# State-space scan block with gated MLP and quantized low-rank linear layer

A Trainium2 kernel in raw Bass, and a series of changes to it. Each change is traced through the code, then its result is given.

The kernel works on token chunks of 128, grouped into strips of 512, and gives each engine its own instruction stream inside one `nc.Block`. Scalar writes the high part of each split weight or activation, Vector writes the low part, and `product` on the PE sums three high and low products into a PSUM bank. The sync engine loads inputs and transposes the part pairs by DMA, while Pool does normalisation scalars and other side work. Every order across engines comes from explicit semaphores: `s_` counts rise by 16 per DMA, and `e_` counts rise by 1 at a time. A prologue on Scalar, Vector and the PE fills the pipeline for the first strip before the chunk loop begins.

## The inputs

The reference program's inputs, by name, type and shape:

~~~text
L0_attn_hidden_states: float32 [1, 2048, 512]
L0_attn_w_in: float32 [1284, 512]
L0_attn_conv_w: float32 [768, 4]
L0_attn_conv_b: float32 [768]
L0_attn_A_log: float32 [4]
L0_attn_D: float32 [4]
L0_attn_dt_bias: float32 [4]
L0_attn_w_out: float32 [512, 512]
L0_attn_ln1_w: float32 [512]
L0_attn_ln2_w: float32 [512]
L0_attn_gate_w: float32 [1792, 512]
L0_attn_up_w: float32 [1792, 512]
L0_attn_down_w: float32 [512, 1792]
L0_ffn_qweight: int32 [512, 512]
L0_ffn_scales: float32 [512, 8]
L0_ffn_zeros: float32 [512, 8]
L0_ffn_lora_A: float32 [16, 512]
L0_ffn_lora_B: float32 [512, 16]
L0_ffn_bias: float32 [512]
~~~

## The kernel

This version passes the check below. Parts that the changes do not touch are left out, as marked.

~~~python
import itertools
from contextlib import ExitStack
import concourse.bass as bass
from concourse import mybir
ALU = mybir.AluOpType
ACT = mybir.ActivationFunctionType
F32 = mybir.dt.float32
F16 = mybir.dt.float16
BF16 = mybir.dt.bfloat16
I32 = mybir.dt.int32
AX_X = mybir.AxisListType.X
P = 128
EPS = 1e-5
ACT_SCALE = 2.0 ** 10
DOWN = ACT_SCALE ** -2
GATED_SCALE = 2.0 ** -54
W_TOP = 14
TINY = 2.0 ** -90
MASKED = -1e30
GROUP = 64
N_WARM = 9
K_CS = 80
N_SP = 16
PARTS = ((0, 0), (0, 1), (1, 0))
def build(nc, x_in, w_in_t, conv_w, conv_b, a_log, d_skip, dt_bias, w_out_t, ln1_w, ln2_w,
          gate_t, up_t, down_t, q_t, scales_t, zeros_t, lora_a, lora_b_t, bias, out):
    T, DM = x_in.shape
    KB = DM // P
    NPROJ = w_in_t.shape[1]
    H = a_log.shape[1]
    DI = w_out_t.shape[0]
    CONV = conv_w.shape[0]
    CB = CONV // P
    NTAP = conv_w.shape[1]
    ZB = DI // P
    INTER = gate_t.shape[1]
    RANK = lora_a.shape[0]
    ST = 512
    NS = T // ST
    CH = ST // P
    NCH = T // P
    PAIR = 2 * P
    NP = INTER // PAIR
    NC = 4
    assert ZB == H == KB == 4 and CB == 2 + H and NTAP == 4 and INTER % PAIR == 0
    LORA_SCALE = 1.0 / RANK
    ctx = ExitStack()
    with ctx:
        def sb(name, shape, dt=F32):
            return ctx.enter_context(nc.sbuf_tensor(name, shape, dt))
        def sem(name):
            return ctx.enter_context(nc.semaphore(name))
# ... lines 53 to 88 left out
        S = sb("S", [P, 2, H, P])
# ... lines 90 to 95 left out
        NG = zeros_t.shape[0]
        R_LORA = 32
# ... lines 98 to 151 left out
        NT = CH * H
# ... lines 153 to 159 left out
        PS = ctx.enter_context(nc.psum_tensor("PS", [P, 8, 512], F32))
        B_P = (0, 1, 2)
        B_TA, B_TB, B_G, B_CS, B_YT, B_SS = range(2, 8)
        W_IN_PIECES = (slice(DI, DI + 2 * P), slice(DI + 2 * P, NPROJ), slice(0, DI))
        W_BANKS = ((4, 5), (6, 7))
        B_MAX = 6
        MAX_AT = (0, 2 * P)
        SLOTS = ((0, 1, 2), (3, 4), (5, 6, 7), (8, 9))
        NPL = CB + ZB
        DT_AT, COL_AT, ROW_AT = 2 * P, 2 * P + 32, 3 * P
        ORDERS = ((0, 1, 2, 4, 5, 3, 6, 7), tuple(range(2 * NS)))
        EARLY_GU = 4
        def order_of(p):
            return ORDERS[min(p, 1)]
        def hn_of(c):
            return (h2n if c < CH and c % 2 else hn)[:, :]
        def hn_parts(c):
            return ((hn_p, n0_p, h2n_p, hn_p)[c] if c < CH else hn_p)[:, :, :]
        def bank(b):
            return PS[:, b, :]
        def heads(b):
            return PS[:, b, :].rearrange("p (h q) -> p h q", h=H)
        def chunk_of(t, c):
            return t[:, bass.ds(c, 1), :].rearrange("p o n -> p (o n)")
        def tokens_of(t, c):
            return t[:, :, :, bass.ds(c * P, P)]
        s_x = [sem(f"s_x{j}") for j in range(CH)]
        s_q = [sem(f"s_q{k}") for k in range(KB)]; s_la = sem("s_la"); s_small = sem("s_small"); s_hb = sem("s_hb"); s_ln1 = sem("s_ln1"); s_alog = sem("s_alog")
        s_win = [sem(f"s_win{k}") for k in range(KB)]; s_wout = sem("s_wout"); s_raw = sem("s_raw")
        s_o = [sem(f"s_o{k}") for k in range(NC)]
        s_n0T = sem("s_n0T"); s_hT = sem("s_hT"); s_h1 = [sem(f"s_h1{c}") for c in range(CH)]; s_h2T = sem("s_h2T")
        s_cT = [sem(f"s_cT{k}") for k in range(NC)]
        e_const = sem("e_const"); e_parts = sem("e_parts")
        e_max = sem("e_max"); e_maxT = sem("e_maxT"); e_max1 = sem("e_max1"); e_all = sem("e_all"); e_wsum = sem("e_wsum"); e_scale = sem("e_scale"); e_whi = sem("e_whi"); e_wlo = sem("e_wlo"); e_small = sem("e_small"); e_fhi = sem("e_fhi"); e_flo = sem("e_flo")
        e_id = sem("e_id"); e_zero = sem("e_zero"); e_wzero = sem("e_wzero"); e_szero = sem("e_szero"); e_zs = sem("e_zs")
        e_aexp = sem("e_aexp"); e_sel = sem("e_sel"); e_wf = sem("e_wf"); e_dve = sem("e_dve"); e_pool = sem("e_pool")
        e_x_bn, e_x_var, e_x_rstd, e_x_scale, e_x_bias, e_n0_hi, e_n0_lo, e_n0_tr = (
            sem(n) for n in "e_x_bn e_x_var e_x_rstd e_x_scale e_x_bias e_n0_hi e_n0_lo e_n0_tr".split())
        e_n0T, e_ffn, e_x1, e_x1_bn, e_x1_var, e_rms1, e_hn_scale = (
            sem(n) for n in "e_n0T e_ffn e_x1 e_x1_bn e_x1_var e_rms1 e_hn_scale".split())
        e_hn_hi, e_hn_lo, e_proj, e_conv, e_hist = (
            sem(n) for n in "e_hn_hi e_hn_lo e_proj e_conv e_hist".split())
        e_tapx, e_taps, e_tanh, e_xbc, e_tanh_z, e_sz, e_dt_mm, e_spx = (
            sem(n) for n in "e_tapx e_taps e_tanh e_xbc e_tanh_z e_sz e_dt_mm e_spx".split())
        e_sp_neg, e_sp_exp, e_dA, e_cs_col, e_xB_tr, e_xB_T, e_cs, e_masked = (
            sem(n) for n in "e_sp_neg e_sp_exp e_dA e_cs_col e_xB_tr e_xB_T e_cs e_masked".split())
        e_Ld, e_wv, e_ecs, e_G, e_S, e_SD, e_cs_cut, e_cs_b = (
            sem(n) for n in "e_Ld e_wv e_ecs e_G e_S e_SD e_cs_cut e_cs_b".split())
        e_Cdec, e_xds, e_Y, e_y, e_dstate, e_state, e_n1, e_wo = (
            sem(n) for n in "e_Cdec e_xds e_Y e_y e_dstate e_state e_n1 e_wo".split())
        e_x2, e_ssq, e_ms, e_rms2, e_h2_hi, e_h2_lo = (
            sem(n) for n in "e_x2 e_ssq e_ms e_rms2 e_h2_hi e_h2_lo".split())
        e_h2T, e_xres, e_ncs, e_gu, e_tanh_g, e_silu_g, e_gated, e_gated_hi = (
            sem(n) for n in "e_h2T e_xres e_ncs e_gu e_tanh_g e_silu_g e_gated e_gated_hi".split())
        e_gated_lo, e_down, e_acc, e_w_gu0, e_w_gu1d, e_w_hi, e_fold, e_wmax = (
            sem(n) for n in "e_gated_lo e_down e_acc e_w_gu0 e_w_gu1d e_w_hi e_fold e_wmax".split())
        e_wmax_all, e_scx, e_wscale, e_dsx, e_descale, e_c_var, e_c_rstd, e_c_scale = (
            sem(n) for n in "e_wmax_all e_scx e_wscale e_dsx e_descale e_c_var e_c_rstd e_c_scale".split())
        e_cn_hi, e_cn_lo, e_cffn, e_c_bias, e_out, e_c_bn = (
            sem(n) for n in "e_cn_hi e_cn_lo e_cffn e_c_bias e_out e_c_bn".split())
        PLAN = {}
        freed = {B_P[0]: (e_x1, 3), B_P[1]: (e_x1, 4), B_P[2]: (e_n0T, 4)}
        turn = itertools.cycle((B_P[2], B_P[0], B_P[1]))
        def put(key, done, b=None):
            b = next(turn) if b is None else b
            PLAN[key] = b, freed[b]
            freed[b] = done
        def put_proj(i, q):
            put(("proj", i, q), (e_conv, i * CB + q + 1) if q < CB else (e_sz, i * ZB + q - CB + 1))
# ... lines 229 to 245 left out
        def gu_bank(p, n, g):
            return PLAN["gu", n, g][0] if p == 0 and n < EARLY_GU else 2 * (n % 2) + g
        block = ctx.enter_context(nc.Block())
        @block.sync
        def _(sp_):
            def load_x(c, j):
                sp_.dma_start(x_t[:, j, :], x_in[bass.ds(c * P, P), :]).then_inc(s_x[j], 16)
# ... lines 253 to 268 left out
            def load_pair(p):
# ... lines 270 to 272 left out
                sp_.dma_start(raw_d[:, :, :], down_t[cols, :].rearrange("(b p) n -> p b n", p=P)).then_inc(s_raw, 16)
            def across(dst, src, done):
                out_ = dst.rearrange("p a k t -> p (a k) t")
                sp_.dma_start_transpose(out_, src.rearrange("p a n -> p (a n)")).then_inc(done, 16)
            def t0(c):
                sp_.wait_ge(e_n0_lo, c - CH + 1)
                sp_.wait_ge(e_ffn, c - 1)
                across(nT[c % 2], n0_p[:, :, :], s_n0T)
            def t1(c):
                sp_.wait_ge(e_hn_lo, c + 1)
                across(tokens_of(h2, c), hn_parts(c), s_h1[c] if c < CH else s_hT)
            def t2(c):
                sp_.wait_ge(e_h2_lo, c + 1)
                sp_.wait_ge(e_proj, (c // CH + 1) * NPL)
                across(tokens_of(h2, c), h2n_p[:, :, :], s_h2T)
            def next_x(c):
                if c + CH < NCH:
                    sp_.wait_ge(e_x1, c + 1)
                    load_x(c + CH, c % CH)
            load_pair(0)
# ... lines 293 to 332 left out
            def chain(ins):
                n_self[0] += 1
                ins.then_inc(e_pool, 1)
                po.wait_ge(e_pool, n_self[0])
            def rsqrt(dst, src):
                return po.tensor_tensor(dst, src, mhalf[:, 0:src.shape[-1]], ALU.pow)
            def shift(dst, r, mean):
                return po.tensor_scalar(dst, r, mean, -1.0, ALU.mult, ALU.mult)
# ... lines 341 to 345 left out
            def xb(c, j):
                po.wait_ge(e_n0_hi, c + 1)
                po.tensor_tensor(x_t[:, j, :], x_t[:, j, :], hb[:, :], ALU.add).then_inc(e_x_bias, 1)
# ... lines 349 to 359 left out
            def scan_d(c, j):
                po.wait_ge(e_S, c + 1)
                po.tensor_tensor(S[:, j % 2, :, :], S[:, j % 2, :, :], d_diag[:, :, :], ALU.add).then_inc(e_SD, 1)
# ... lines 363 to 369 left out
            def pair_max(p):
                po.wait_ge(e_wmax, p + 1)
                po.partition_all_reduce(mxa3[:, :], mx3[:, :], P, bass.bass_isa.ReduceOp.max).then_inc(e_wmax_all, 1)
# ... lines 373 to 457 left out
            def c_bias(c):
                po.wait_ge(e_cn_hi, c + 1)
                po.tensor_tensor(chunk_of(xs, c), chunk_of(xs, c), hb[:, :], ALU.add).then_inc(e_c_bias, 1)
# ... lines 461 to 464 left out
                if c + NC < NCH:
                    c_norm(c + NC, c % NC)
        @block.scalar
        def _(ac):
            def hi0(c, j):
                ac.wait_ge(e_x_scale, c + 1)
                if 0 < c <= CH:
                    ac.wait_ge(e_n0_tr, c)
                if c == CH:
                    ac.wait_ge(s_h1[1], 16)
                elif c > CH:
                    ac.wait_ge(s_n0T, (c - CH) * 16)
                for dst in ((n0[:, :],) if c < CH else (n0[:, :], n0_p[:, 0, :])):
                    last = ac.activation(dst, x_t[:, j, :], ACT.Identity, scale=r0[:, c:c + 1], bias=b0[:, c:c + 1])
                last.then_inc(e_n0_hi, 1)
            def tc0(c):
                ac.wait_ge(e_n0_tr, c + 1)
                if c - 1 > 0:
                    ac.wait_ge(e_ffn, c - 1)
                ac.activation(nT32[c % 2].rearrange("p k t -> p (k t)"), bank(B_TA), ACT.Copy).then_inc(e_n0T, 1)
            def hi1(c, j):
                ac.wait_ge(e_hn_scale, c + 1)
                if c > CH:
                    ac.wait_ge(s_hT, (c - CH) * 16)
                elif c == CH:
                    ac.wait_ge(s_h1[CH - 1], 16)
                elif c == CH - 1:
                    ac.wait_ge(s_h1[0], 16)
                if 2 <= c < CH:
                    ac.wait_ge(e_hn_lo, c - 1)
                for dst in (hn_of(c), hn_parts(c)[:, 0, :]):
                    last = ac.activation(dst, chunk_of(xs, c), ACT.Identity, scale=r1[:, c, 1:2], bias=b1[:, c, 1:2])
                last.then_inc(e_hn_hi, 1)
            def hi2(c, j):
                ac.wait_ge(e_rms2, c + 1)
                if c > 0:
                    ac.wait_ge(s_h2T, c * 16)
                ac.activation(h2n_p[:, 0, :], x2[:, j % 2, :], ACT.Copy, scale=r2[:, c:c + 1]).then_inc(e_h2_hi, 1)
            def renorm(c):
                if c > 0:
                    ac.wait_ge(e_x2, c)
                ac.activation(n1[:, :], chunk_of(xs, c), ACT.Identity, scale=r1[:, c, 0:1], bias=b1[:, c, 0:1]).then_inc(e_n1, 1)
            def square(c, j):
                ac.wait_ge(e_x2, c + 1)
                ac.activation(junk[:, :], x2[:, j % 2, :], ACT.Square, accum_out=ssq[:, c:c + 1]).then_inc(e_ssq, 1)
            def scan1(c, j):
                s = j % 2
                ac.wait_ge(e_xB_tr, c + 1)
                if c - 1 > 0:
                    ac.wait_ge(e_dstate, c - 1)
                ac.activation(tm[:, s, :, :], PS[:, B_TB, 0:2 * P].rearrange("p (a t) -> p a t", a=2), ACT.Copy).then_inc(e_xB_T, 1)
            def scan_ecs(c, j):
                ac.wait_ge(e_cs, c + 1)
# ... lines 518 to 544 left out
            def conv(i, b):
                w = b % 2
                src = bank(PLAN["proj", i, b][0])
                ac.wait_ge(e_proj, i * NPL + b + 1)
                if i * CB + (b - 1) > 0:
                    ac.wait_ge(e_taps, i * CB + (b - 1))
                if i > 0:
                    ac.wait_ge(e_hist, i * CB + (b + 1 - CB))
                ac.activation(pre[:, w, 0:NTAP - 1], hist[:, b, :], ACT.Copy)
                ac.activation(pre[:, w, NTAP - 1:], src, ACT.Copy)
                last = ac.activation(xbc[i % 2][:, b, :], src, ACT.Identity, scale=cw[:, b, NTAP - 1:NTAP], bias=cb[:, b:b + 1])
                last.then_inc(e_conv, 1)
                ac.wait_ge(e_conv, i * CB + (b + 1))
                ac.activation(hist[:, b, :], pre[:, w, ST:], ACT.Copy).then_inc(e_hist, 1)
            def tanh(i, b):
                if i * CB + b > 0:
                    ac.wait_ge(e_xbc, i * CB + b)
                ac.wait_ge(e_taps, i * CB + (b + 1))
                ac.activation(th[:, 0, :], xbc[i % 2][:, b, :], ACT.Tanh).then_inc(e_tanh, 1)
            def tanh_z(i, h):
                if i * ZB + h > 0:
                    ac.wait_ge(e_sz, i * ZB + h)
                ac.wait_ge(e_proj, i * NPL + CB + h + 1)
                ac.activation(th[:, 1, :], bank(PLAN["proj", i, CB + h][0]), ACT.Tanh, scale=d_ih[:, :]).then_inc(e_tanh_z, 1)
            def sp_exp(i):
                ac.wait_ge(e_sp_neg, i + 1)
                ac.activation(sp[:, 2, :], sp[:, 1, :], ACT.Exp).then_inc(e_sp_exp, 1)
# ... lines 572 to 576 left out
            def slot_b(i, q):
                if q < CB:
                    tanh(i, q)
            def w_in_hi(piece):
                for k in range(KB):
                    last = ac.activation(w_in[0][:, k, piece], raw_in[:, k, piece], ACT.Copy, scale=lsw[:, k:k + 1])
                last.then_inc(e_whi, 1)
            def step(c):
                i, j = divmod(c, CH)
# ... lines 586 to 609 left out
                if i + 1 < NS:
                    slot_a(i + 1, SLOTS[j][0])
                    slot_b(i + 1, SLOTS[j][0])
                    if j == 0:
                        sp_exp(i + 1)
                else:
                    gate(0, j)
                square(c, j)
                if i + 1 < NS:
                    slot_a(i + 1, SLOTS[j][1])
                if c == 2 * CH + 2:
                    cut_a(0)
                if c == 2 * CH + 3:
                    cut_b(0)
            def prologue():
                hi0(4, 0)
                for k in range(KB):
                    ac.activation(w_ffn[0][:, k, :], wf[:, k, :], ACT.Copy, scale=sw[:, 0:1]).then_inc(e_fhi, 1)
                ac.wait_ge(e_small, 1)
                conv(0, 0)
                hi0(5, 1)
                conv(0, 1)
                w_in_hi(W_IN_PIECES[2])
                sp_exp(0)
                tanh(0, 0)
                conv(0, 2)
                tanh(0, 1)
                hi1(4, 0)
                hi0(6, 2)
                conv(0, 3)
                tanh(0, 2)
                conv(0, 4)
                tanh(0, 3)
                hi1(5, 1)
                hi0(7, 3)
                conv(0, 5)
                tanh(0, 4)
                tanh_z(0, 0)
                tanh(0, 5)
                hi1(6, 2)
                hi0(8, 0)
                tanh_z(0, 1)
                tanh_z(0, 2)
                scan_ecs(0, 0)
                scan1(0, 0)
                hi1(7, 3)
                tanh_z(0, 3)
                scan_decay(0, 0)
                scan2(0, 0)
            def w_in_sum(k):
                ac.wait_ge(s_win[k], 16)
                ac.activation(stage[:, :].bitcast(BF16)[:, k * NPROJ:(k + 1) * NPROJ], raw_in[:, k, :], ACT.Abs, accum_out=mxk[:, k:k + 1]).then_inc(e_wsum, 1)
            ac.wait_ge(e_wzero, 2)
            ac.dma_start(sc[0:NG, :], scales_t).then_inc(s_la, 16)
# ... lines 664 to 680 left out
            tc0(3)
            hi1(0, 0)
            w_in_sum(2)
            hi1(1, 1)
            w_in_sum(3)
            hi1(2, 2)
            hi1(3, 3)
            ac.wait_ge(e_scale, 2)
            w_in_hi(W_IN_PIECES[0])
            w_in_hi(W_IN_PIECES[1])
            def cut_b(p):
                if p > 0:
                    ac.wait_ge(e_gu, p * (2 * NS))
                    ac.wait_ge(e_down, p * (NS * CH))
                hi_gu(1)
                ac.activation(w_dn[0], raw_d[:, :, :], ACT.Copy, scale=sw3[:, 2:3]).then_inc(e_w_hi, 1)
            def gate(p, n):
                s = p * (2 * NS) + n
                k = order_of(p)[n]
                ac.wait_ge(e_gu, s + 1)
                ac.wait_ge(e_descale, p + 1)
                ac.activation(gt[:, n % 2, :], bank(gu_bank(p, n, 0)), ACT.Tanh, scale=dgh[:, :]).then_inc(e_tanh_g, 1)
                ac.wait_ge(e_gated, s + 1)
                if k >= NS:
# ... lines 705 to 708 left out
                    dst = mB[0][:, i % 2, :]
                else:
                    dst = mA[0][:, k, :]
                ac.activation(dst, gp[:, n % 2, :], ACT.Copy).then_inc(e_gated_hi, 1)
            prologue()
            for c in range(NCH):
# ... lines 715 to 735 left out
        def _(ve):
            n_self = [0]
            def chain(ins):
                n_self[0] += 1
                ins.then_inc(e_dve, 1)
                ve.wait_ge(e_dve, n_self[0])
            def link(ins, s, count):
                ins.then_inc(s, 1)
                ve.wait_ge(s, count)
# ... lines 745 to 764 left out
            def prep0(c, j):
                ve.wait_ge(s_x[j], (c * 1 + (CH - j)) * (16 // CH))
                stats(x_t[:, j, :], mv0[:, c, :], st6[:, 0, :], e_x_bn, c * 2, e_x_var)
# ... lines 768 to 771 left out
            def ffn_weight(k):
# ... lines 773 to 775 left out
                chain(ve.scalar_tensor_tensor(wf[:, k, :], bank(s_), LORA_SCALE, q_raw[:, k, :], ALU.mult, ALU.mult))
                ve.scalar_tensor_tensor(wf[:, k, :], bank(z), LORA_SCALE, wf[:, k, :], ALU.mult, ALU.add).then_inc(e_wf, 1)
            def ffn_max():
                ve.wait_ge(e_wf, KB)
                for k in range(KB):
                    chain(ve.tensor_reduce(mxf[:, k:k + 1], wf[:, k, :], AX_X, ALU.max, apply_absolute_value=True))
                ve.tensor_reduce(mx[:, 0:1], mxf[:, :], AX_X, ALU.max).then_inc(e_max, 1)
            def max_row(n):
                ve.wait_ge(e_maxT, n + 1)
                ve.tensor_reduce(mx1[:, n:n + 1], PS[0:1, B_MAX, MAX_AT[n]:MAX_AT[n] + P], AX_X, ALU.max).then_inc(e_max1, 1)
            def max_all(n):
                ve.wait_ge(e_all, n + 1)
                chain(ve.tensor_copy(mxa[:, n:n + 1], PS[:, B_MAX, MAX_AT[n] + P:MAX_AT[n] + P + 1]))
            def ffn_scale():
# ... lines 790 to 792 left out
                chain(ve.tensor_scalar(d_f[:, :], pw[:, 0:1], 0.5 * 2.0 ** -W_TOP / ACT_SCALE, None, ALU.mult))
            def ffn_lo():
                for k in range(KB):
                    ve.wait_ge(e_fhi, k + 1)
                    ve.scalar_tensor_tensor(w_ffn[1][:, k, :], wf[:, k, :], sw[:, 0:1], w_ffn[0][:, k, :],
                                            ALU.mult, ALU.subtract).then_inc(e_flo, 1)
            def w_in_bound():
                ve.wait_ge(s_ln1, 16)
                ve.wait_ge(e_wsum, KB)
                chain(ve.tensor_tensor(mxk[:, :], mxk[:, :], ln1[:, :], ALU.mult))
                ve.tensor_reduce(mx[:, 1:2], mxk[:, :], AX_X, ALU.max, apply_absolute_value=True).then_inc(e_max, 1)
            def w_in_scale():
                max_all(1)
                power_of_two(pw[:, 1:2], sw[:, 1:2], mxa[:, 1:2], chain)
                chain(ve.tensor_scalar(lsw[:, :], ln1[:, :], sw[:, 1:2], None, ALU.mult))
                ve.sem_inc(e_scale, 1)
            def small_scales():
                chain(ve.tensor_scalar(d_i[:, :], pw[:, 1:2], 2.0 ** -W_TOP / ACT_SCALE, None, ALU.mult))
                chain(ve.tensor_scalar(d_ih[:, :], d_i[:, :], 0.5, None, ALU.mult))
                ve.wait_ge(s_small, 16 * 5)
                chain(ve.tensor_scalar(cw[:, :, :], cw[:, :, :], d_ih[:, :], None, ALU.mult))
                chain(ve.tensor_scalar(cb[:, :], cb[:, :], 0.5, None, ALU.mult))
                ve.wait_ge(e_aexp, 1)
                chain(ve.tensor_scalar(a_all[:, :].rearrange("p (c h) -> p c h", c=CH),
                                       a_neg[:, :].unsqueeze(1).broadcast_to([P, CH, H]), -1.0, None, ALU.mult))
                ve.sem_inc(e_small, 1)
            def w_in_lo(n):
                ve.wait_ge(e_whi, n + 1)
                piece = W_IN_PIECES[n]
                for k in range(KB):
                    last = ve.scalar_tensor_tensor(w_in[1][:, k, piece], raw_in[:, k, piece], lsw[:, k:k + 1], w_in[0][:, k, piece],
                                                   ALU.mult, ALU.subtract)
                last.then_inc(e_wlo, 1)
            def lo(pair_, src):
                return ve.tensor_tensor(pair_[:, 1, :], src, pair_[:, 0, :], ALU.subtract)
            def lo0(c, j):
                ve.wait_ge(e_n0_hi, c + 1)
                lo(n0_p, n0[:, :]).then_inc(e_n0_lo, 1)
            def lo1(c, j):
                ve.wait_ge(e_hn_hi, c + 1)
                lo(hn_parts(c), hn_of(c)).then_inc(e_hn_lo, 1)
            def lo2(c):
                ve.wait_ge(e_h2_hi, c + 1)
                ve.scalar_tensor_tensor(h2n_p[:, 1, :], x2[:, c % 2, :], r2[:, c:c + 1], h2n_p[:, 0, :],
                                        ALU.mult, ALU.subtract).then_inc(e_h2_lo, 1)
            def x1_stats(c, j, b):
                ve.wait_ge(e_ffn, c + 1)
                ve.wait_ge(e_x_bias, c + 1)
                link(ve.scalar_tensor_tensor(chunk_of(xs, c), bank(b), 0.5 / ACT_SCALE if c < CH else d_f[:, :], x_t[:, j, :], ALU.mult, ALU.add),
                     e_x1, c + 1)
                stats(chunk_of(xs, c), mv1[:, c, :], st6[:, 1, :], e_x1_bn, c * 2, e_x1_var)
            def cut_decay(i, k):
                base = i * 3
                rows = PS[:, B_TB, ROW_AT:ROW_AT + P]
                if k == 0:
                    ve.wait_ge(e_cs_col, i + 1)
                    ve.tensor_copy(cs_b[0:K_CS, :], rows[0:K_CS]).then_inc(e_cs_cut, 1)
                    ve.tensor_scalar(ncs[:, i % 2, :], PS[:, B_TB, COL_AT:COL_AT + NT], -1.0, None, ALU.mult).then_inc(e_ncs, 1)
                elif k == 1:
                    ve.wait_ge(e_cs_cut, base + 1)
# ... lines 853 to 894 left out
            def taps(i, b, beside=None):
                w = b % 2
                ve.wait_ge(e_conv, i * CB + (b + 1))
                base = (i * CB + b) * 2
                for k in range(NTAP - 1):
                    if k > 0:
                        ve.wait_ge(e_tapx, base + k)
                    ins = ve.scalar_tensor_tensor(xbc[i % 2][:, b, :], pre[:, w, k:k + ST], cw[:, b, k:k + 1], xbc[i % 2][:, b, :],
                                                  ALU.mult, ALU.add)
                    ins.then_inc(e_tapx if k < NTAP - 2 else e_taps, 1)
                    if beside is not None:
                        softplus(i, beside + k)
            def silu(i, b):
                ve.wait_ge(e_tanh, i * CB + (b + 1))
                ve.scalar_tensor_tensor(xbc[i % 2][:, b, :], th[:, 0, :], 1.0, xbc[i % 2][:, b, :], ALU.add, ALU.mult).then_inc(e_xbc, 1)
            def silu_z(i, h):
                ve.wait_ge(e_tanh_z, i * ZB + (h + 1))
                ve.scalar_tensor_tensor(szs[i % 2][:, h, :], th[:, 1, :], 1.0, bank(PLAN["proj", i, CB + h][0]), ALU.add, ALU.mult).then_inc(e_sz, 1)
# ... lines 913 to 918 left out
            def maxima_gu():
                for g in range(2):
                    ve.tensor_reduce(mx3[:, g:g + 1], raw_gu[:, g, :, :], mybir.AxisListType.XY, ALU.max, apply_absolute_value=True)
            def maximum_d():
                ve.tensor_reduce(mx3[:, 2:3], raw_d[:, :, :], mybir.AxisListType.XY, ALU.max, apply_absolute_value=True).then_inc(e_wmax, 1)
            def scales(p):
                n = [0]
                def lk(ins):
                    n[0] += 1
                    link(ins, e_scx, p * 4 + n[0])
# ... lines 929 to 938 left out
            def cut_a(p):
                ve.wait_ge(e_w_hi, p * 2 + 1)
                lo_gu(0).then_inc(e_w_gu0, 1)
            def cut_b(p):
                ve.wait_ge(e_w_hi, p * 2 + 2)
                lo_gu(1).then_inc(e_w_gu1d, 1)
                ve.scalar_tensor_tensor(w_dn[1].rearrange("p b n -> p (b n)"), raw_d[:, :, :].rearrange("p b n -> p (b n)"), sw3[:, 2:3],
                                        w_dn[0].rearrange("p b n -> p (b n)"), ALU.mult, ALU.subtract).then_inc(e_w_gu1d, 1)
            def softplus(i, k):
                base = i * N_SP
                v, m, u, s1, s2, q = (sp[:, n, :] for n in range(6))
                def rep(t):
                    return t[:, :].unsqueeze(1).broadcast_to([P, CH, H])
                def four(t):
                    return t.rearrange("p (c h) -> p c h", c=CH)
                if k == 0:
                    ve.wait_ge(e_dt_mm, i + 1)
                    ve.scalar_tensor_tensor(four(v), four(PS[:, B_TB, DT_AT:DT_AT + NT]), d_i[:, :], rep(dtb), ALU.mult, ALU.add).then_inc(e_spx, 1)
                elif k == 1:
                    ve.wait_ge(e_spx, base + 1)
                    ve.tensor_scalar(m, v, -1.0, None, ALU.mult).then_inc(e_spx, 1)
                elif k == 2:
                    ve.wait_ge(e_spx, base + 2)
                    ve.tensor_tensor(m, m, v, ALU.min).then_inc(e_sp_neg, 1)
                elif k == 3:
                    ve.wait_ge(e_sp_exp, i + 1)
                    ve.tensor_scalar(s1, u, 2.0, None, ALU.add).then_inc(e_spx, 1)
                elif k == 4:
                    ve.wait_ge(e_spx, base + 3)
                    ve.reciprocal(s2, s1).then_inc(e_spx, 1)
                elif k == 5:
                    ve.wait_ge(e_spx, base + 4)
                    ve.tensor_tensor(s1, u, s2, ALU.mult).then_inc(e_spx, 1)
                elif k == 6:
                    ve.wait_ge(e_spx, base + 5)
                    ve.tensor_tensor(s2, s1, s1, ALU.mult).then_inc(e_spx, 1)
                elif k == 7:
                    ve.wait_ge(e_spx, base + 6)
                    ve.tensor_scalar(q, s2, 1.0 / 15, None, ALU.mult).then_inc(e_spx, 1)
                elif k < 14:
                    ve.wait_ge(e_spx, base + (k - 1))
                    ve.scalar_tensor_tensor(q, q, 1.0 / (13 - 2 * (k - 8)), s2, ALU.add, ALU.mult).then_inc(e_spx, 1)
                elif k == 14:
                    ve.wait_ge(e_spx, base + 13)
                    ve.scalar_tensor_tensor(q, q, 1.0, s1, ALU.add, ALU.mult).then_inc(e_spx, 1)
                elif k == 15:
                    ve.tensor_scalar(v, v, 0.0, None, ALU.max).then_inc(e_spx, 1)
                elif k == 16:
                    ve.wait_ge(e_spx, base + 15)
                    ve.scalar_tensor_tensor(dt[:, i % 2, :], q, 2.0, v, ALU.mult, ALU.add).then_inc(e_spx, 1)
                else:
                    ve.wait_ge(e_spx, base + N_SP)
                    ve.tensor_tensor(dA[:, :, 0:NT], *(t.unsqueeze(1).broadcast_to([P, 3, NT]) for t in (dt[:, i % 2, :], a_all[:, :])),
                                     ALU.mult).then_inc(e_dA, 1)
            def slot_a(i, q, beside=None):
                if q < CB:
                    taps(i, q, beside)
                else:
                    silu_z(i, q - CB)
            def slot_b(i, q):
                if q < CB:
                    silu(i, q)
            def prologue():
                lo0(4, 0)
                ffn_lo()
                prep0(5, 1)
                taps(0, 0)
                lo0(5, 1)
                softplus(0, 0)
                softplus(0, 1)
                softplus(0, 2)
                taps(0, 1)
                silu(0, 0)
                w_in_lo(2)
                x1_stats(4, 0, PLAN["f", 4][0])
                prep0(6, 2)
                taps(0, 2, 3)
                silu(0, 1)
                lo1(4, 0)
                lo0(6, 2)
                taps(0, 3, 6)
                silu(0, 2)
                x1_stats(5, 1, PLAN["f", 5][0])
                prep0(7, 3)
                taps(0, 4, 9)
                silu(0, 3)
                lo1(5, 1)
                lo0(7, 3)
                taps(0, 5, 12)
                softplus(0, 15)
                softplus(0, 16)
                softplus(0, 17)
                silu(0, 4)
                x1_stats(6, 2, PLAN["f", 6][0])
                prep0(8, 0)
                silu_z(0, 0)
                silu(0, 5)
                lo1(6, 2)
                lo0(8, 0)
                silu_z(0, 1)
                cut_decay(0, 0)
                cut_decay(0, 1)
                cut_decay(0, 2)
                cut_decay(0, 3)
                silu_z(0, 2)
                x1_stats(7, 3, PLAN["f", 7][0])
                prep0(9, 1)
                silu_z(0, 3)
                lo1(7, 3)
                weights(0, 0)
                scan1(0, 0)
# ... lines 1050 to 1128 left out
            x1_stats(2, 2, B_P[0])
            lo1(1, 1)
            w_in_bound()
            clear()
            x1_stats(3, 3, B_P[1])
            max_row(1)
            lo1(2, 2)
            w_in_scale()
            lo1(3, 3)
            prep0(4, 0)
            w_in_lo(0)
            small_scales()
            w_in_lo(1)
            def descale(p):
                back = 2.0 ** -W_TOP / ACT_SCALE
                ve.tensor_scalar(dgh[:, :], pw3[:, 0:1], 0.5 * back, None, ALU.mult)
                link(ve.tensor_scalar(d_tmp[:, :], pw3[:, 0:1], pw3[:, 1:2], pw3[:, 2:3], ALU.mult, ALU.mult), e_dsx, p + 1)
                ve.tensor_scalar(d_d[:, :], d_tmp[:, :], 0.5 * back * back / GATED_SCALE * 2.0 ** -W_TOP, None, ALU.mult).then_inc(e_descale, 1)
            def gate_up(p, n):
                s = p * (2 * NS) + n
                w = n % 2
                ve.wait_ge(e_tanh_g, s + 1)
                link(ve.scalar_tensor_tensor(gt[:, w, :], gt[:, w, :], 1.0, bank(gu_bank(p, n, 0)), ALU.add, ALU.mult), e_silu_g, s + 1)
                ve.scalar_tensor_tensor(gp[:, w, :], gt[:, w, :], GATED_SCALE, bank(gu_bank(p, n, 1)), ALU.mult, ALU.mult).then_inc(e_gated, 1)
            def gate_lo(p, n):
                k = order_of(p)[n]
                ve.wait_ge(e_gated_hi, p * (2 * NS) + n + 1)
                hi, lo_ = (mB[0][:, k % 2, :], mB[1][:, k % 2, :]) if k >= NS else (mA[0][:, k, :], mA[1][:, k, :])
                ve.tensor_tensor(lo_, gp[:, n % 2, :], hi, ALU.subtract).then_inc(e_gated_lo, 1)
            prologue()
# ... lines 1159 to 1195 left out
            def c_stats(c, k):
                stats(chunk_of(xs, c), mvC[:, c, :], st6[:, k % 2, :], e_c_bn, c * 2, e_c_var)
            def c_lo(c, k):
                ve.wait_ge(e_cn_hi, c + 1)
                lo(c_np[k], c_n[k]).then_inc(e_cn_lo, 1)
# ... lines 1201 to 1206 left out
            def c_begin():
                ve.wait_ge(e_acc, (NP - 1) * NCH + CH)
                for c in range(NC):
                    c_stats(c, c)
# ... lines 1211 to 1221 left out
        def _(pe):
            def product(out_, lhs, rhs, n_k, first=True, last=True):
                todo = [(k, a, b) for k in range(n_k) for a, b in PARTS]
                for n, (k, a, b) in enumerate(todo):
                    ins = pe.matmul(out_, lhs(a, b, k), rhs(a, b, k), start=first and n == 0, stop=last and n == len(todo) - 1)
                return ins
# ... lines 1228 to 1236 left out
            def f(c):
                b, freed = PLAN["f", c]
                if c == CH:
                    pe.wait_ge(e_flo, KB)
                pe.wait_ge(s_n0T, (c - CH + 1) * 16)
                pe.wait_ge(*freed)
                product(bank(b), lambda a, b, k: nT[c % 2][:, a, k, :], lambda a, b, k: w_ffn[b][:, k, :], KB).then_inc(e_ffn, 1)
            def proj(i, q):
                b, freed = PLAN["proj", i, q]
                at = DI + q * P if q < CB else (q - CB) * P
                tokens = slice(i * ST, (i + 1) * ST)
                if q == 0:
                    if i == 0:
                        for c in range(CH):
                            pe.wait_ge(s_h1[c], 16)
                        pe.wait_ge(e_wlo, 1)
                    else:
                        pe.wait_ge(s_hT, i * CH * 16)
                if i == 0 and q == CB:
                    pe.wait_ge(e_wlo, 3)
                pe.wait_ge(*freed)
                product(bank(b), lambda a, b, k: w_in[b][:, k, at:at + P], lambda a, b, k: h2T[a][:, k, tokens], KB).then_inc(e_proj, 1)
            def steps(i):
                if i == 0:
                    pe.wait_ge(e_wlo, 2)
                else:
                    pe.wait_ge(e_xB_T, (i - 1) * CH + 2)
                for j in range(CH):
                    last = product(PS[:, B_TB, DT_AT + j * H:DT_AT + (j + 1) * H],
                                   lambda a, b, k: h2T[a][:, k, (i * CH + j) * P:(i * CH + j + 1) * P],
                                   lambda a, b, k: w_in[b][:, k, NPROJ - H:NPROJ], KB)
                last.then_inc(e_dt_mm, 1)
            def csm(i):
                pe.wait_ge(e_dA, i + 1)
                if i > 0:
                    pe.wait_ge(e_xB_T, (i - 1) * CH + 4)
                pe.matmul(PS[:, B_TB, COL_AT:COL_AT + NT], tri[:, :], dA[:, 0, 0:NT], start=True, stop=True)
                pe.matmul(PS[0:K_CS, B_TB, ROW_AT:ROW_AT + P], dA[:, :, :].rearrange("p r n -> p (r n)")[:, 0:K_CS], tri[:, :],
                          start=True, stop=True).then_inc(e_cs_col, 1)
            def s1(c):
                i, j = divmod(c, CH)
# ... lines 1278 to 1285 left out
                if c > 0:
                    pe.wait_ge(e_xB_T, c)
                if j == 2 and i + 1 < NS:
                    pe.wait_ge(e_spx, (i + 1) * N_SP + 1)
                for n in range(2):
                    last = pe.transpose(PS[:, B_TB, n * P:(n + 1) * P], xbc[i % 2][:, n, cols], ident[:, :])
                last.then_inc(e_xB_tr, 1)
            def decay_rows(b, j, alone):
# ... lines 1294 to 1302 left out
            def s1_bc(c):
                i, j = divmod(c, CH)
                cols = slice(j * P, (j + 1) * P)
                if j == 0:
                    pe.wait_ge(e_xbc, (i + 1) * CB)
                if c > 0:
                    pe.wait_ge(e_S, c)
                pe.matmul(heads(B_G), xbc[i % 2][:, 1, cols], xbc[i % 2][:, 2:CB, cols], start=True, stop=True).then_inc(e_G, 1)
            def s2_diag(c, j):
                s = j % 2
                pe.wait_ge(e_SD, c + 1)
                pe.wait_ge(e_xB_T, c + 1)
                if c > 0:
                    pe.wait_ge(e_y, c)
# ... lines 1317 to 1336 left out
                    pe.wait_ge(s_wout, 16)
                pe.wait_ge(e_y, c + 1)
                pe.wait_ge(*freed)
                for h in range(H):
                    last = pe.matmul(bank(b), y[:, h, (c % CH) * P:(c % CH + 1) * P], w_out[:, h, :], start=h == 0, stop=h == H - 1)
                last.then_inc(e_wo, 1)
            def prologue():
                proj(0, 0)
                proj(0, 1)
                steps(0)
                f(4)
                proj(0, 2)
                proj(0, 3)
                f(5)
                proj(0, 4)
                proj(0, 5)
                f(6)
                proj(0, 6)
                proj(0, 7)
                csm(0)
                f(7)
                proj(0, 8)
                s1(0)
                proj(0, 9)
                s1_bc(0)
                s1_mask(0)
            def step(c):
# ... lines 1364 to 1369 left out
                s2_diag(c, j)
                s2_state(c, j)
                if c + 1 < NCH:
                    s1_mask(c + 1)
                s2_inner(c, j)
                if c + 1 < NCH:
                    s1_bc(c + 1)
                if i + 1 < NS:
                    proj(i + 1, SLOTS[j][0])
                    if j == 0:
                        steps(i + 1)
                    if j == 2:
                        csm(i + 1)
                else:
                    gate_up(0, j)
                w(c)
                if i + 1 < NS:
                    for q in SLOTS[j][1:]:
                        proj(i + 1, q)
            def keep_warm(n):
                for _ in range(n):
                    pe.matmul(bank(B_SS), junk[:, 0:P], junk[:, :], start=True, stop=True)
            def first_t0(c):
# ... lines 1393 to 1395 left out
                for k in range(KB):
                    last = pe.transpose(PS[:, B_TA, k * P:(k + 1) * P], n0[:, k * P:(k + 1) * P], ident[:, :])
                last.then_inc(e_n0_tr, 1)
            def first_f(c):
# ... lines 1400 to 1407 left out
            def max_turn(n):
                pe.wait_ge(e_max, n + 1)
                pe.transpose(PS[0:1, B_MAX, MAX_AT[n]:MAX_AT[n] + P], mx[:, n:n + 1], ident[:, :]).then_inc(e_maxT, 1)
            def max_spread(n):
                pe.wait_ge(e_max1, n + 1)
                pe.matmul(PS[:, B_MAX, MAX_AT[n] + P:MAX_AT[n] + P + 1], tri[0:1, :], mx1[0:1, n:n + 1], start=True, stop=True).then_inc(e_all, 1)
            pe.wait_ge(e_zero, 1)
            keep_warm(N_WARM)
# ... lines 1416 to 1438 left out
            def gate_up(p, n):
# ... lines 1440 to 1446 left out
                if p == 0 and x == 0:
                    pe.wait_ge(s_h2T, (k + 1) * CH * 16)
                if p == 0 and n < EARLY_GU:
                    for g in range(2):
# ... lines 1451 to 1455 left out
                if p == 0 and n == EARLY_GU + 1:
                    pe.wait_ge(e_x2, NCH)
                    pe.wait_ge(e_xB_T, NCH)
                for g in range(2):
                    last = product(bank(gu_bank(p, n, g)), lambda a, b, kb: w_gu[b][:, g, kb, x * P:(x + 1) * P],
# ... lines 1461 to 1464 left out
            def down(p, i):
# ... lines 1466 to 1468 left out
                for t in range(CH):
# ... lines 1470 to 1473 left out
                    product(bank(4 + t), lambda a, b, kb: (mA[a][:, i, cols] if kb == 0 else mB[a][:, i % 2, cols]),
                            lambda a, b, kb: w_dn[b][:, kb, :], 2).then_inc(e_down, 1)
            def pair(p):
                for n in range(EARLY_GU if p == 0 else 0, NS + 2):
# ... lines 1478 to 1485 left out
            def c_f(c, k):
                pe.wait_ge(s_cT[k], (c // NC + 1) * 16)
                if c >= NC:
                    pe.wait_ge(e_out, c - NC + 1)
                product(bank(k), lambda a, b, kb: cT[k][:, a, kb, :], lambda a, b, kb: w_ffn[b][:, kb, :], KB).then_inc(e_cffn, 1)
            for p in range(NP):
                pair(p)
# ... lines 1493 to 1495 left out
def kernel(L0_attn_hidden_states, L0_attn_w_in, L0_attn_conv_w, L0_attn_conv_b, L0_attn_A_log, L0_attn_D,
# ... lines 1497 to 1502 left out
    def columns(v):
        return np.asarray(v).reshape(-1, P).T
# ... lines 1505 to 1527 left out
    args = {n: nc.dram_tensor(n, a.shape, mybir.dt.from_np(a.dtype), kind="ExternalInput").ap() for n, a in arrays.items()}
    out = nc.dram_tensor("out", arrays["x_in"].shape, F32, kind="ExternalOutput").ap()
# ... lines 1530 to 1533 left out
~~~

## The check

Each version is built for the chip and then run in the instruction-level simulator with its race detector on. The run must end, and the outputs must be finite and agree with the reference within bounds. A version can fail by a data race (a PSUM bank conflict among them), a semaphore race, a deadlock, NaN or inf, wrong values, a read of memory that it has not written, or a refusal by the build. The simulator fills memory that was never written with NaN and refuses most reads of bytes that still belong to an earlier tile.

## Change 1, to the kernel above

~~~diff
--- before.py
+++ after.py
@@ -280,7 +280,7 @@
                 across(nT[c % 2], n0_p[:, :, :], s_n0T)
             def t1(c):
                 sp_.wait_ge(e_hn_lo, c + 1)
-                across(tokens_of(h2, c), hn_parts(c), s_h1[c] if c < CH else s_hT)
+                across(tokens_of(h2, c), hn_parts(c), s_hT)
             def t2(c):
                 sp_.wait_ge(e_h2_lo, c + 1)
                 sp_.wait_ge(e_proj, (c // CH + 1) * NPL)
@@ -471,7 +471,7 @@
                 if 0 < c <= CH:
                     ac.wait_ge(e_n0_tr, c)
                 if c == CH:
-                    ac.wait_ge(s_h1[1], 16)
+                    ac.wait_ge(s_hT, 2 * 16)
                 elif c > CH:
                     ac.wait_ge(s_n0T, (c - CH) * 16)
                 for dst in ((n0[:, :],) if c < CH else (n0[:, :], n0_p[:, 0, :])):
~~~

The change makes every transpose of `t1` increment `s_hT`, and `hi0` at `c == CH` waits for `s_hT` at 32 in place of `s_h1[1]` at 16. Two things are to be checked: whether every wait on `s_h1` in `hi1` and `proj` has an increment that meets it, and whether each threshold on `s_hT` proves that the transposes it stands for have landed.

The one printed place that raised `s_h1` was the last argument of `across` in `t1`, which now names `s_hT` for every chunk. `hi1` still waits for `s_h1[0]` at chunk 3 and `s_h1[CH - 1]` at chunk 4, and `proj(0, 0)` waits for all four. Those counts stay 0. Scalar issues `hi1(3, 3)` before its prologue and stops at `ac.wait_ge(s_h1[0], 16)`. `e_hn_hi` therefore stays at 3, and Vector stops in `lo1(3, 3)`, which waits for 4. `prep0(4, 0)` is queued behind it. `e_hn_lo` stays at 3, so `t1(3)` waits for 4, and the PE stops in `proj(0, 0)`. No step left can raise `s_h1`, so the engines deadlock.

The thresholds are a second fault. `t1(0)`, `t1(1)` and `t1(2)` wait only for `e_hn_lo` at 1, 2 and 3 and can be in flight together, so `s_hT` at 32 does not show that `t1(1)` has left `n0_p`. That wait stands in `hi0(4, 0)`, behind the stopped `hi1(3, 3)`, and is never reached.

Verdict: it deadlocks.

Result: the version deadlocked.

~~~text
DeadlockException: Deadlock detected!
simulate(): machine quiescent with 27 timeline(s) still parked — deadlock:
  core 0 I-2267: parked on SemWait { wait: SyncWait { sync_type: semaphore, id: 172, ant_name: Some("e_hn_hi"), wait_mode: sem_ge_imm, wait_value: Some(4), wait_reg: None }, receive_overhead_ns: 7 }
  core 0 I-2269: parked on DeviceAcquire { device: Engine { engine: DVE, component: WAIT_STAGE }, role: OTHER, parts: DeviceParts { mask: 65535, mode: 0 } }
  core 0 I-2271: parked on DeviceAcquire { device: Engine { engine: DVE, component: WAIT_STAGE }, role: OTHER, parts: DeviceParts { mask: 65535, mode: 0 } }
  core 0 I-2273: parked on DeviceAcquire { device: Engine { engine: DVE, component: WAIT_STAGE }, role: OTHER, parts: DeviceParts { mask: 65535, mode: 0 } }
[cut]
~~~

## Change 2, to the kernel above

~~~diff
--- before.py
+++ after.py
@@ -190,7 +190,7 @@
         s_n0T = sem("s_n0T"); s_hT = sem("s_hT"); s_h1 = [sem(f"s_h1{c}") for c in range(CH)]; s_h2T = sem("s_h2T")
         s_cT = [sem(f"s_cT{k}") for k in range(NC)]
         e_const = sem("e_const"); e_parts = sem("e_parts")
-        e_max = sem("e_max"); e_maxT = sem("e_maxT"); e_max1 = sem("e_max1"); e_all = sem("e_all"); e_wsum = sem("e_wsum"); e_scale = sem("e_scale"); e_whi = sem("e_whi"); e_wlo = sem("e_wlo"); e_small = sem("e_small"); e_fhi = sem("e_fhi"); e_flo = sem("e_flo")
+        e_max = sem("e_max"); e_maxT = sem("e_maxT"); e_max1 = sem("e_max1"); e_all = sem("e_all"); e_wsum = sem("e_wsum"); e_scale = sem("e_scale"); e_whi = sem("e_whi"); e_wlo = sem("e_wlo"); e_fhi = sem("e_fhi"); e_flo = sem("e_flo")
         e_id = sem("e_id"); e_zero = sem("e_zero"); e_wzero = sem("e_wzero"); e_szero = sem("e_szero"); e_zs = sem("e_zs")
         e_aexp = sem("e_aexp"); e_sel = sem("e_sel"); e_wf = sem("e_wf"); e_dve = sem("e_dve"); e_pool = sem("e_pool")
         e_x_bn, e_x_var, e_x_rstd, e_x_scale, e_x_bias, e_n0_hi, e_n0_lo, e_n0_tr = (
@@ -623,9 +623,6 @@
                     cut_b(0)
             def prologue():
                 hi0(4, 0)
-                for k in range(KB):
-                    ac.activation(w_ffn[0][:, k, :], wf[:, k, :], ACT.Copy, scale=sw[:, 0:1]).then_inc(e_fhi, 1)
-                ac.wait_ge(e_small, 1)
                 conv(0, 0)
                 hi0(5, 1)
                 conv(0, 1)
@@ -687,7 +684,10 @@
             hi1(3, 3)
             ac.wait_ge(e_scale, 2)
             w_in_hi(W_IN_PIECES[0])
+            for k in range(KB):
+                ac.activation(w_ffn[0][:, k, :], wf[:, k, :], ACT.Copy, scale=sw[:, 0:1]).then_inc(e_fhi, 1)
             w_in_hi(W_IN_PIECES[1])
+            w_in_hi(W_IN_PIECES[2])
             def cut_b(p):
                 if p > 0:
                     ac.wait_ge(e_gu, p * (2 * NS))
@@ -815,7 +815,6 @@
                 ve.wait_ge(e_aexp, 1)
                 chain(ve.tensor_scalar(a_all[:, :].rearrange("p (c h) -> p c h", c=CH),
                                        a_neg[:, :].unsqueeze(1).broadcast_to([P, CH, H]), -1.0, None, ALU.mult))
-                ve.sem_inc(e_small, 1)
             def w_in_lo(n):
                 ve.wait_ge(e_whi, n + 1)
                 piece = W_IN_PIECES[n]
@@ -1000,16 +999,14 @@
                     silu(i, q)
             def prologue():
                 lo0(4, 0)
-                ffn_lo()
                 prep0(5, 1)
                 taps(0, 0)
-                lo0(5, 1)
                 softplus(0, 0)
                 softplus(0, 1)
                 softplus(0, 2)
+                lo0(5, 1)
                 taps(0, 1)
                 silu(0, 0)
-                w_in_lo(2)
                 x1_stats(4, 0, PLAN["f", 4][0])
                 prep0(6, 2)
                 taps(0, 2, 3)
@@ -1135,10 +1132,12 @@
             lo1(2, 2)
             w_in_scale()
             lo1(3, 3)
+            small_scales()
+            w_in_lo(0)
+            ffn_lo()
             prep0(4, 0)
-            w_in_lo(0)
-            small_scales()
             w_in_lo(1)
+            w_in_lo(2)
             def descale(p):
                 back = 2.0 ** -W_TOP / ACT_SCALE
                 ve.tensor_scalar(dgh[:, :], pw3[:, 0:1], 0.5 * back, None, ALU.mult)
@@ -1256,16 +1255,16 @@
                     pe.wait_ge(e_wlo, 3)
                 pe.wait_ge(*freed)
                 product(bank(b), lambda a, b, k: w_in[b][:, k, at:at + P], lambda a, b, k: h2T[a][:, k, tokens], KB).then_inc(e_proj, 1)
-            def steps(i):
-                if i == 0:
-                    pe.wait_ge(e_wlo, 2)
-                else:
-                    pe.wait_ge(e_xB_T, (i - 1) * CH + 2)
-                for j in range(CH):
-                    last = product(PS[:, B_TB, DT_AT + j * H:DT_AT + (j + 1) * H],
-                                   lambda a, b, k: h2T[a][:, k, (i * CH + j) * P:(i * CH + j + 1) * P],
-                                   lambda a, b, k: w_in[b][:, k, NPROJ - H:NPROJ], KB)
-                last.then_inc(e_dt_mm, 1)
+                if q == 0:
+                    if i == 0:
+                        pe.wait_ge(e_wlo, 2)
+                    else:
+                        pe.wait_ge(e_xB_T, (i - 1) * CH + 2)
+                    for j in range(CH):
+                        last = product(PS[:, B_TB, DT_AT + j * H:DT_AT + (j + 1) * H],
+                                       lambda a, b, k: h2T[a][:, k, (i * CH + j) * P:(i * CH + j + 1) * P],
+                                       lambda a, b, k: w_in[b][:, k, NPROJ - H:NPROJ], KB)
+                    last.then_inc(e_dt_mm, 1)
             def csm(i):
                 pe.wait_ge(e_dA, i + 1)
                 if i > 0:
@@ -1343,7 +1342,6 @@
             def prologue():
                 proj(0, 0)
                 proj(0, 1)
-                steps(0)
                 f(4)
                 proj(0, 2)
                 proj(0, 3)
@@ -1376,8 +1374,6 @@
                     s1_bc(c + 1)
                 if i + 1 < NS:
                     proj(i + 1, SLOTS[j][0])
-                    if j == 0:
-                        steps(i + 1)
                     if j == 2:
                         csm(i + 1)
                 else:
~~~

The change moves the `w_ffn` cut ahead of both prologues, adds earlier calls for the third `w_in` piece, drops `e_small`, and folds `steps` into `proj`. Two things are to be checked: whether `conv` reads `cw` and `cb` only after `small_scales` has written them, and whether the `w_in_hi(W_IN_PIECES[2])` in the Scalar `prologue` is ordered against `w_in_lo(2)` and `proj`.

`conv(0, 0)` reads `cw` and `cb` after waiting for `e_proj` at 1. `proj(0, 0)` raises that count after `pe.wait_ge(e_wlo, 1)`, and `w_in_lo(0)` raises `e_wlo` to 1. Vector now issues `small_scales()` before `w_in_lo(0)`, and each write there goes through `chain`, which waits for its completion on `e_dve`. `e_wlo` at 1 thus stands for finished `cw` and `cb`, without `e_small`.

The third piece is columns 0 to DI. The early call raises `e_whi` to 3, at which `w_in_lo(2)` reads it. The prologue's call follows `hi0(5, 1)`, which needs `s_n0T` at 16, hence `t0(4)` and `lo0(4, 0)`, issued behind `w_in_lo(2)`. The Trainium skill's PSUM page calls Vector's queue strict FIFO, so the end of `lo0(4, 0)` covers that read and the first write it waited for. `proj(0, 0)` to `proj(0, 5)` and the folded products read columns from DI up. `proj(0, 6)` follows `f(6)`, which needs `s_n0T` at 48, hence `hi0(6, 2)`, behind the repeated write in Scalar's strict FIFO. Both orders hold.

Verdict: it passes the check.

Result: the version passed the check.

## Change 3, to the kernel above

~~~diff
--- before.py
+++ after.py
@@ -623,9 +623,6 @@
                     cut_b(0)
             def prologue():
                 hi0(4, 0)
-                for k in range(KB):
-                    ac.activation(w_ffn[0][:, k, :], wf[:, k, :], ACT.Copy, scale=sw[:, 0:1]).then_inc(e_fhi, 1)
-                ac.wait_ge(e_small, 1)
                 conv(0, 0)
                 hi0(5, 1)
                 conv(0, 1)
~~~

The change removes from the Scalar `prologue` the copies of `wf` into `w_ffn[0]`, which increment `e_fhi`, and the wait on `e_small`. Two things are to be checked: whether `e_fhi` reaches the counts that `ffn_lo` waits for, and whether `conv` reads `cw` and `cb` only after `small_scales` has written them.

The removed loop held the only printed increments of `e_fhi`. `ffn_lo` waits for 1 to 4 and stands in the Vector prologue behind `lo0(4, 0)`. With the count at 0 Vector would stop there, `e_flo` would stay 0, and `f(4)`, which needs 4, would hold the PE. That is one fault.

`conv(0, 0)` reads `cw[:, b, NTAP - 1:NTAP]` and `cb[:, b:b + 1]` once `e_proj` is 1. `proj(0, 0)` raises that after `pe.wait_ge(e_wlo, 1)`. Vector issues `prep0(4, 0)`, then `w_in_lo(0)`, which raises `e_wlo` to 1, and only then `small_scales()`, which rescales `cw` and `cb` in place. The removed `ac.wait_ge(e_small, 1)` tied Scalar to the end of those writes. What remains covers Vector through `w_in_lo(0)` only, so the Identity activation in `conv(0, 0)` can read `cb` before its rescaling: a data race.

This is met before the stall. The PE issues `proj(0, 0)` ahead of `f(4)`, and Vector issues `small_scales()` ahead of `ffn_lo()`, so both sides of the race run while the engines still move.

Verdict: it fails with a data race.

Result: the version failed with a data race.

~~~text
RaceCondition: Single-core race (core 0)
READ(cb) without proper synchronization with prior op WRITE(cb) which is DVE instruction #83, but this READ is only synchronized with DVE instructions through #79.
Prior Instruction I-2281 : DVE TensorScalarPtr wait:S[e_dve]>=27 out=[dt.float32@cb_set:[[6, 128], [1, 6]]] in=[dt.float32@cb_set:[[6, 128], [1, 6]], 0.5] op0=AluOpType.mult reverse0=False op1=AluOpType.bypass reverse1=False apply_transpose=False is_tensor_scalar_addr=False is_scalar_tensor_tensor=False is_tensor_tensor_scan=False negate_second_output=False  update:S[e_dve]++1
[cut]
~~~
